# A change to a kernel

A Trainium2 kernel in raw Bass. Each change is traced through the code before it is run; then its result is given, and at the end why.

## The inputs

From the reference program:

~~~python
kernel_name = 'mk_flamingo_gated_d4_seqx_r4_c07a69'
~~~

The reference program's inputs, by name, type and shape:

~~~text
x: float32 [32, 112, 256]
ctx_1024: float32 [32, 375, 256]
mask_BxS2_bk0: bool [32, 375]
mask_BxSxS2_fk0: float32 [32, 112, 375]
mask_BxS2_bf1: bool [32, 375]
mask_BxSxS2_ik1: int32 [32, 112, 375]
g_xattn: float32 [4]
g_ffn: float32 [4]
L0_xattn_Wq: float32 [256, 256]
L0_xattn_bq: float32 [256]
L0_xattn_Wk: float32 [256, 256]
L0_xattn_bk: float32 [256]
L0_xattn_Wo: float32 [256, 256]
L0_xattn_bo: float32 [256]
L0_ffn_Wr: float32 [256, 8]
L0_ffn_norm_w: float32 [8, 256]
L0_ffn_Wg: float32 [8, 256, 512]
L0_ffn_Wu: float32 [8, 256, 512]
L0_ffn_Wd: float32 [8, 512, 256]
L0_ffn_f_norm: float32 [256]
L0_ffn_fWg: float32 [256, 128]
L0_ffn_fWu: float32 [256, 128]
L0_ffn_fWd: float32 [128, 256]
L1_ffn_ew: float32 [6, 3]
L1_ffn_act_w: float32 [6]
L1_ffn_We: float32 [20, 256, 256]
L1_ffn_be: float32 [20, 256]
L1_ffn_Wq: float32 [6, 256, 256]
L1_ffn_Wk: float32 [6, 256, 256]
L1_ffn_Wv: float32 [6, 256, 256]
L1_ffn_Wo: float32 [6, 256, 256]
L1_ffn_ln_g: float32 [256]
L1_ffn_ln_b: float32 [256]
L2_xattn_Wq: float32 [256, 256]
L2_xattn_bq: float32 [256]
L2_xattn_Wk: float32 [256, 256]
L2_xattn_bk: float32 [256]
L2_xattn_Wv: float32 [256, 256]
L2_xattn_bv: float32 [256]
L2_xattn_Wo: float32 [256, 256]
L2_xattn_bo: float32 [256]
L2_ffn_ternary_weight: int32 [256, 256]
L2_ffn_bias: float32 [256]
L2_ffn_act_scale: float32 []
L3_xattn_gamma: float32 [256]
L3_xattn_beta: float32 [256]
L3_ffn_router_w: float32 [8, 256]
L3_ffn_router_b: float32 [8]
L3_ffn_expert_weights: float32 [8, 256, 256]
~~~

## The kernel

This version passes the check below. Parts that the changes do not touch are left out, as marked.

~~~python
import concourse.bass as bass
from concourse import mybir
from itertools import count as counter
F32 = mybir.dt.float32
U32 = mybir.dt.uint32
I32 = mybir.dt.int32
U8 = mybir.dt.uint8
ALU = mybir.AluOpType
ACT = mybir.ActivationFunctionType
AX = mybir.AxisListType
B, S, D, L = 32, 112, 256, 375
P = 128
DC = D // P
KC = 3
KR = L // KC
NB = 8
ITERS = B // NB
BODY = 2 * NB
LN_EPS = 1e-5
BIG = 3e38
# ... lines 21 to 23 left out
def sem(nc, name):
    return nc.alloc_semaphore(f"{name}_{next(SERIAL)}")
def sb(nc, name, shape, dtype):
    return nc.alloc_sbuf_tensor(f"{name}_{next(SERIAL)}", shape, dtype)
def batch(t, b):
    return t[:, bass.ds(b, 1), :].rearrange("p a d -> p (a d)")
# ... lines 30 to 41 left out
        def _(sp):
            sp.wait_ge(k.stored, 16 * (B // 2))
# ... lines 44 to 128 left out
def first_attention(k, m):
    nc = k.nc
    CT, XR, AHEAD, LAG = 4, 4, 10, 3
    with nc.cleanup_on_exit():
# ... lines 133 to 140 left out
        w.ctx_t = sb(nc, "ctx_t", [P, CT, DC, L], F32)
        w.ctx_t_loaded = [sem(nc, f"ctx_t{j}_loaded") for j in range(CT)]
        begin(k, w)
        stats = sb(nc, "stats", [S, B, 6], F32)
        mean_var = sb(nc, "mean_var", [S, B, 2], F32)
        var_eps = sb(nc, "var_eps", [S, B], F32)
        rstd = sb(nc, "rstd", [S, B], F32)
        xn = sb(nc, "xn", [S, XR, D], F32)
        xn_t = sb(nc, "xn_t", [P, 2, DC, S], F32)
# ... lines 150 to 152 left out
        add = sb(nc, "add", [S, 2, L], F32)
        probs = sb(nc, "probs", [S, LAG, L], F32)
        neg_top = sb(nc, "neg_top", [S, LAG], F32)
        row_sum = sb(nc, "row_sum", [S, B], F32)
        gain = sb(nc, "gain", [S, B], F32)
        probs_t = sb(nc, "probs_t", [KR, 2, KC, S], F32)
        att_t = sb(nc, "att_t", [P, 2, DC, S], F32)
        XNT, Q, SCORE, PT, ATT, OUT = 0, 1, 2, 4, 5, 6
# ... lines 161 to 166 left out
        ctx_loaded = [sem(nc, f"ctx{j}_loaded") for j in range(NB)]
# ... lines 168 to 195 left out
                def norm_scale(g):
                    cut = slice(g * GROUP, (g + 1) * GROUP)
                    pool.wait_ge(s["mean_done"], (g + 1) * GROUP)
                    pool.tensor_scalar(var_eps[:, cut], mean_var[:, cut, 1], LN_EPS, None, ALU.add).then_inc(s["eps_added"], 1)
                    pool.wait_ge(s["eps_added"], g + 1)
                    pool.tensor_tensor(rstd[:, cut], var_eps[:, cut], k.neg_half[0:S, 0:GROUP], ALU.pow).then_inc(s["rstd_done"], 1)
# ... lines 202 to 245 left out
                def norm(j):
                    dve.wait_ge(s["rstd_done"], j // GROUP + 1)
                    dve.wait_ge(s["mean_done"], j + 1)
                    if j >= XR:
                        dve.wait_ge(s["xn_transposed"], j - XR + 1)
                    dve.tensor_scalar(xn[:, j % XR, :], batch(k.x_sb, j), mean_var[:, j, 0:1], rstd[:, j:j + 1], ALU.subtract, ALU.mult).then_inc(s["normed"], 1)
# ... lines 252 to 262 left out
                def row_gain(j):
                    cut = slice(j, j + 1)
                    dve.wait_ge(s["probs_done"], j + 1)
                    dve.reciprocal(gain[:, cut], row_sum[:, cut]).then_inc(s["inv_done"], 1)
                    dve.wait_ge(s["inv_done"], j + 1)
                    dve.tensor_scalar(gain[:, cut], gain[:, cut], k.tg[0:S, 0:1], None, ALU.mult).then_inc(s["gain_done"], 1)
                def residual(j):
                    x = batch(k.x_sb, j)
                    dve.wait_ge(s["gain_done"], j + 1)
                    dve.wait_ge(s["bias_added"], j + 1)
                    dve.wait_ge(s["out_done"], j + 1)
                    dve.scalar_tensor_tensor(x, k.ps[0:S, OUT + j % 2, 0:D], gain[:, j:j + 1], x, ALU.mult, ALU.add).then_inc(s["residual_done"], 1)
# ... lines 275 to 334 left out
                def exp(j):
                    v = j % LAG
                    act.wait_ge(s["logits_done"], j + 1)
                    act.activation(probs[:, v, :], probs[:, v, :], ACT.Exp, bias=neg_top[:, v:v + 1], scale=-1.0,
                                   accum_out=row_sum[:, j:j + 1]).then_inc(s["probs_done"], 1)
# ... lines 340 to 351 left out
                def load_ctx(j):
                    act.wait_ge(s["att_done"], j - NB + 1)
                    act.dma_start(k.ctx_sb[:, j % NB, :, :], k.inputs["ctx_1024"][j % B]).then_inc(ctx_loaded[j % NB], 16)
# ... lines 355 to 452 left out
def masked_attention(k, layer):
    nc = k.nc
    SCALE = D ** -0.5
    CT, MR, LAG, XR, AHEAD = 4, 3, 3, 4, 10
    mask_dram = k.inputs["mask_BxSxS2_fk0"] if layer == 1 else k.inputs["mask_BxSxS2_ik1"]
    with nc.cleanup_on_exit():
        mask_in = sb(nc, "mask_in", [S, MR, 2, L], F32 if layer == 1 else I32)
        ctx_t = sb(nc, "ctx_t", [P, CT, DC, L], F32)
        stats = sb(nc, "stats", [S, B, 6], F32)
        mean_var = sb(nc, "mean_var", [S, B, 2], F32)
        var_eps = sb(nc, "var_eps", [S, B], F32)
        rstd = sb(nc, "rstd", [S, B], F32)
        xn = sb(nc, "xn", [S, XR, D], F32)
        xn_t = sb(nc, "xn_t", [P, 2, DC, S], F32)
        keep = sb(nc, "keep", [S, 2, L], F32)
        add = sb(nc, "add", [S, 2, L], F32)
        kept = sb(nc, "kept", [S, 2, L], F32)
        probs = sb(nc, "probs", [S, LAG, L], F32)
        neg_top = sb(nc, "neg_top", [S, LAG], F32)
        row_sum = sb(nc, "row_sum", [S, B], F32)
        probs_t = sb(nc, "probs_t", [KR, 2, KC, S], F32)
        gain = sb(nc, "gain", [S, B], F32)
# ... lines 475 to 481 left out
        XNT, SCORE, PT, OUT = 0, 2, 4, 6
# ... lines 483 to 487 left out
        ctx_loaded = [sem(nc, f"ctx{j}_loaded") for j in range(NB)]
        ctx_t_loaded = [sem(nc, f"ctx_t{j}_loaded") for j in range(CT)]
        mask_loaded = [sem(nc, f"mask{j}_loaded") for j in range(MR)]
        with nc.Block() as block:
            @block.sync
            def _(sp):
                def load_masks(q):
                    if q >= MR:
                        sp.wait_ge(s["masks_done"], 2 * (q - MR + 1))
                    sp.dma_start(mask_in[:, q % MR, :, :], mask_dram[q, :, 0:2 * L].rearrange("s (u l) -> s u l", u=2)).then_inc(mask_loaded[q % MR], 16)
                def load_ctx_t(j):
                    if j >= CT:
                        sp.wait_ge(s["scores_done"], j - CT + 1)
                    sp.dma_start(ctx_t[:, j % CT, :, :], k.ctx_t_dram[j]).then_inc(ctx_t_loaded[j % CT], 16)
                for j in range(B):
                    if j % 2 == 0:
                        load_masks(j // 2)
                    load_ctx_t(j)
                for j in range(NB):
                    sp.wait_ge(ctx_loaded[j], 16 * (B // NB))
            @block.gpsimd
            def _(pool):
                def norm_scale(g):
                    cut = slice(g * GROUP, (g + 1) * GROUP)
                    pool.wait_ge(s["mean_done"], (g + 1) * GROUP)
                    pool.tensor_scalar(var_eps[:, cut], mean_var[:, cut, 1], LN_EPS, None, ALU.add).then_inc(s["eps_added"], 1)
                    pool.wait_ge(s["eps_added"], g + 1)
                    pool.tensor_tensor(rstd[:, cut], var_eps[:, cut], k.neg_half[0:S, 0:GROUP], ALU.pow).then_inc(s["rstd_done"], 1)
# ... lines 516 to 524 left out
                        pool.tensor_scalar(add[:, u, :], mask_in[:, j // 2 % MR, u, :], 0.0, 9e15, ALU.is_equal, ALU.mult).then_inc(s["add_done"], 1)
# ... lines 526 to 535 left out
                    pool.tensor_tensor(gain[:, cut], sum_sq[:, cut], k.neg_half[0:S, 0:1], ALU.pow).then_inc(s["gain_done"], 1)
# ... lines 537 to 547 left out
            def _(dve):
                def statistics(j):
                    dve.bn_stats(stats[:, j, :], batch(k.x_sb, j)).then_inc(s["stats_done"], 1)
                    dve.wait_ge(s["stats_done"], j + 1)
                    dve.bn_aggr(mean_var[:, j, :], stats[:, j, :]).then_inc(s["mean_done"], 1)
                def norm(j):
# ... lines 554 to 557 left out
                    dve.tensor_scalar(xn[:, j % XR, :], batch(k.x_sb, j), mean_var[:, j, 0:1], rstd[:, j:j + 1], ALU.subtract, ALU.mult).then_inc(s["normed"], 1)
                def mask_scores(j):
# ... lines 560 to 571 left out
                def row_gain(j):
                    cut = slice(j, j + 1)
                    dve.wait_ge(s["probs_done"], j + 1)
                    dve.tensor_scalar(row_sum[:, cut], row_sum[:, cut], 1e-30, None, ALU.max).then_inc(s["sum_cut"], 1)
# ... lines 576 to 578 left out
                    dve.tensor_scalar(gain[:, cut], gain[:, cut], k.tg[0:S, layer:layer + 1], None, ALU.mult).then_inc(s["gain_done"], 1)
                def residual(j):
                    x = batch(k.x_sb, j)
                    dve.wait_ge(s["gain_done"], j + 1)
                    dve.wait_ge(s["att_done"], j + 1)
                    dve.scalar_tensor_tensor(x, k.ps[0:S, OUT + j % 2, 0:D], gain[:, j:j + 1], x, ALU.mult, ALU.add).then_inc(s["residual_done"], 1)
# ... lines 585 to 602 left out
                    dve.scalar_tensor_tensor(x, o_scaled[:, j % 2, :], gain[:, j:j + 1], x, ALU.mult, ALU.add).then_inc(s["residual_done"], 1)
# ... lines 604 to 632 left out
            def _(act):
                def copy_xn(j):
# ... lines 635 to 638 left out
                    act.activation(xn_t[:, u, :, :], k.ps[:, XNT + u, 0:DC * S].rearrange("p (c q) -> p c q", c=DC), ACT.Copy,
                                   scale=-SCALE).then_inc(s["xn_t_copied"], 1)
                def exp(j):
                    v = j % LAG
                    act.wait_ge(s["logits_done"], j + 1)
                    act.activation(probs[:, v, :], probs[:, v, :], ACT.Exp, bias=neg_top[:, v:v + 1], scale=-1.0,
                                   accum_out=row_sum[:, j:j + 1]).then_inc(s["probs_done"], 1)
                def copy_probs_t(j):
# ... lines 647 to 651 left out
                def load_ctx(j):
                    act.wait_ge(s["att_done"], j - NB + 1)
                    act.dma_start(k.ctx_sb[:, j % NB, :, :], k.inputs["ctx_1024"][j % B]).then_inc(ctx_loaded[j % NB], 16)
# ... lines 655 to 668 left out
            def _(pe):
                def transpose_xn(j):
                    u = j % 2
                    pe.wait_ge(s["normed"], j + 1)
                    if j >= 2:
                        pe.wait_ge(s["xn_t_copied"], j - 1)
                    for c in range(DC):
                        mm = pe.transpose(k.ps[:, XNT + u, c * S:(c + 1) * S], xn[:, j % XR, c * P:(c + 1) * P], k.ident[0:S, 0:S])
                    mm.then_inc(s["xn_transposed"], 1)
                def scores(j):
                    u = j % 2
                    pe.wait_ge(s["xn_t_copied"], j + 1)
                    pe.wait_ge(ctx_t_loaded[j % CT], 16 * (j // CT + 1))
                    if j >= 2:
                        pe.wait_ge(s["kept_done"], j - 1)
                    for c in range(DC):
                        mm = pe.matmul(k.ps[0:S, SCORE + u, 0:L], xn_t[:, u, c, :], ctx_t[:, j % CT, c, :], start=c == 0, stop=c == DC - 1)
                    mm.then_inc(s["scores_done"], 1)
                def transpose_probs(j):
                    u = j % 2
                    pe.wait_ge(s["probs_done"], j + 1)
                    if j >= 2:
                        pe.wait_ge(s["probs_t_copied"], j - 1)
                    for r in range(KC):
                        mm = pe.transpose(k.ps[0:KR, PT + u, r * S:(r + 1) * S], probs[:, j % LAG, r:L:KC], k.ident[0:S, 0:S])
                    mm.then_inc(s["probs_transposed"], 1)
                def attend(j):
                    u = j % 2
                    if j >= NB:
                        pe.wait_ge(ctx_loaded[j % NB], 16 * (j // NB))
                    pe.wait_ge(s["probs_t_copied"], j + 1)
                    if j >= 2:
                        pe.wait_ge(s["residual_done"] if layer == 1 else s["o_centred"], j - 1)
                    for r in range(KC):
                        mm = pe.matmul(k.ps[0:S, OUT + u, 0:D], probs_t[:, u, r, :], k.ctx_sb[0:KR, j % NB, r, :], start=r == 0, stop=r == KC - 1)
                    mm.then_inc(s["att_done"], 1)
                transpose_xn(0)
                for j in range(B + LAG):
# ... lines 707 to 710 left out
                    if j < B:
                        scores(j)
                    if 0 <= j - 2 < B:
                        attend(j - 2)
E, F, F4, TOP_K, CAPACITY = 8, 512, 128, 2, 1024
FC = F // P
G = NB
GH = 2
HS = G // GH * S
ROWS = E * CAPACITY
TILES = 4
# ... lines 722 to 724 left out
def mixture_weights(k, w):
# ... lines 726 to 731 left out
    w.norm = sb(nc, "norm", [P, E, DC], F32)
# ... lines 733 to 736 left out
    w.counts = sb(nc, "counts", [S, E], F32)
    w.stats = sb(nc, "stats", [S, B, 6], F32)
    w.mean_var = sb(nc, "mean_var", [S, B, 2], F32)
    w.var_eps = sb(nc, "var_eps", [S, B], F32)
    w.rstd = sb(nc, "rstd", [S, B], F32)
    w.both_eps = sb(nc, "both_eps", [S, B], F32)
# ... lines 743 to 748 stand in the diff
    s = w.s
    cut = slice(g * G, (g + 1) * G)
    half, neg_half = k.half[0:S, 0:G], k.neg_half[0:S, 0:G]
    if part == 0:
        pool.wait_ge(s["mean_done"], (g + 1) * G)
        pool.tensor_scalar(w.both_eps[:, cut], w.mean_var[:, cut, 1], 1.0 + RMS_EPS, LN_EPS * RMS_EPS, ALU.mult, ALU.add).then_inc(s["scale_step"], 1)
        pool.wait_ge(s["scale_step"], 4 * g + 1)
        pool.tensor_tensor(w.xr_scale[:, cut], w.both_eps[:, cut], neg_half, ALU.pow).then_inc(s["xr_scales_done"], 1)
    elif part == 1:
        pool.tensor_tensor(w.root[:, cut], w.both_eps[:, cut], half, ALU.pow).then_inc(s["scale_step"], 1)
        pool.tensor_scalar(w.var_eps[:, cut], w.mean_var[:, cut, 1], LN_EPS, None, ALU.add).then_inc(s["scale_step"], 1)
    else:
        pool.wait_ge(s["scale_step"], 4 * g + 3)
        pool.tensor_tensor(w.rstd[:, cut], w.var_eps[:, cut], neg_half, ALU.pow).then_inc(s["scale_step"], 1)
        pool.wait_ge(s["scale_step"], 4 * g + 4)
        pool.tensor_tensor(w.r_inv[:, cut], w.root[:, cut], w.rstd[:, cut], ALU.mult).then_inc(s["r_invs_done"], 1)
def route_tokens(k, w):
    nc = k.nc
    GROUPS = B // G
    HJ = G // GH
    with nc.cleanup_on_exit():
# ... lines 770 to 775 left out
        probs = sb(nc, "probs", [S, G, E], F32)
        best = sb(nc, "best", [S, G, 8], F32)
        best_at = sb(nc, "best_at", [S, G, 8], U32)
        best_f = sb(nc, "best_f", [S, G, 8], F32)
        route = sb(nc, "route", [S, TOP_K, G, E], F32)
# ... lines 781 to 784 left out
        picked = sb(nc, "picked", [S, 2, TOP_K, G, E], F32)
        row_late = sb(nc, "row_late", [S, 2, TOP_K, G], F32)
        put_f = sb(nc, "put_f", [S, TOP_K, G], F32)
        put_at = sb(nc, "put_at", [S, 2, TOP_K, G], U32)
        over = sb(nc, "over", [S, G], F32)
        kept = sb(nc, "kept", [S, G], F32)
# ... lines 791 to 795 left out
        XT, GATE, UP, LOGITS, PLACES, DOWN = 0, 2, 3, 4, 5, 6
        names = ("normed transposed xt_copied logits_done logits_read exps_done best_found routes_done places_done places_read dve_step put_ready "
                 "gate_done gated_done up_done hidden_done down_done self_added added")
        s = {n: sem(nc, n) for n in names.split()}
        scattered = [sem(nc, f"scattered{g}") for g in range(GROUPS)]
        with nc.Block() as block:
            @block.sync
            def _(sp):
                for e in range(E):
                    sp.dma_start(w.wg[:, e, :, :], k.inputs["L0_ffn_Wg"][e]).then_inc(w.expert_loaded[e], 16)
                    sp.dma_start(w.wu[:, e, :, :], k.inputs["L0_ffn_Wu"][e]).then_inc(w.expert_loaded[e], 16)
                    sp.dma_start(w.wd[:, e, :, :], k.inputs["L0_ffn_Wd"][e]).then_inc(w.expert_loaded[e], 16)
            @block.gpsimd
            def _(pool):
# ... lines 810 to 818 left out
                for g in range(GROUPS):
                    pool.wait_ge(scattered[g], 16 * G * TOP_K)
            @block.vector
            def _(dve):
# ... lines 823 to 887 left out
                def set_gains(g):
                    cut = slice(g * G, (g + 1) * G)
                    tg = k.tg[0:S, 4:5]
# ... lines 891 to 1014 left out
def run_experts(k, w):
# ... lines 1016 to 1018 left out
    with nc.cleanup_on_exit():
        rows = sb(nc, "rows", [P, 2, TILES, D], F32)
# ... lines 1021 to 1029 left out
        with nc.Block() as block:
# ... lines 1031 to 1080 left out
            def _(pe):
                def transpose(u):
# ... lines 1083 to 1085 left out
                    for c in range(DC):
                        for t in range(TILES):
                            mm = pe.transpose(k.ps[:, RT + c, t * P:(t + 1) * P], rows[:, u % 2, t, c * P:(c + 1) * P], k.ident[:, :])
# ... lines 1089 to 1101 left out
                for n in range(N * FC):
# ... lines 1103 to 1112 left out
                    if n >= 2:
                        pe.wait_ge(s["hidden_done"], n - 1)
                    for c in range(DC):
                        mm = pe.matmul(k.ps[:, UP + n % 2, :], w.wu[:, e, c, f * P:(f + 1) * P], rows_t[:, u % 2, c, :], start=c == 0, stop=c == DC - 1)
                    mm.then_inc(s["up_done"], 1)
                    if f == 0 and u:
                        down(u - 1)
# ... lines 1120 to 1167 stand in the diff
PS = PAIR * S
STREAMS = NB // PAIR
HQ = HEADS // 4
NLN_EPS = 1e-6
def searched_edges():
    first = 0
    out = []
    for c in range(NODES):
        sources = min(c + 1, 5)
        start = c - sources
        out.append(((first + sources - 1, c), (first, start + 1), (first + sources // 2, start + sources // 2 + 1)))
        first += sources
    return out
def searched_weights(k, w):
# ... lines 1182 to 1184 left out
    with nc.cleanup_on_exit():
        scalars_loaded = sem(nc, "scalars_loaded")
        rows_loaded = sem(nc, "rows_loaded")
        node_loaded = [sem(nc, f"node{c}_loaded") for c in range(NODES)]
# ... lines 1189 to 1205 left out
        with nc.Block() as block:
# ... lines 1207 to 1217 left out
            def _(act):
# ... lines 1219 to 1224 left out
                for c in range(NODES):
                    act.wait_ge(node_loaded[c], 112)
                    act.activation(w.wq[:, c, :, :], we[:, c % RING, 0, :, :], ACT.Copy, scale=ew[:, 3 * c:3 * c + 1])
                    act.activation(w.wo[:, c, :, :], w.wo[:, c, :, :], ACT.Copy, scale=act_w[:, c:c + 1]).then_inc(wo_scaled, 1)
# ... lines 1229 to 1231 left out
                    act.activation(w.wv[:, c, :, :], k.ps[:, 5, :].rearrange("p (a d) -> p a d", a=DC), ACT.Copy).then_inc(products_copied, 1)
# ... lines 1233 to 1300 left out
def searched_network(k):
    nc = k.nc
    edges = searched_edges()
    with nc.cleanup_on_exit():
# ... lines 1305 to 1310 left out
        stats = sb(nc, "stats", [S, NB, 6], F32)
        mean_var = sb(nc, "mean_var", [S, NB, 2], F32)
        var_eps = sb(nc, "var_eps", [S, NB], F32)
        rstd = sb(nc, "rstd", [S, NB], F32)
# ... lines 1315 to 1322 left out
        xn = sb(nc, "xn", [S, PAIR, D], F32)
# ... lines 1324 to 1330 left out
        probs = sb(nc, "probs", [S, 2, 4, PAIR * HQ, S], F32)
        probs_t = sb(nc, "probs_t", [S, PAIR, HEADS, S], F32)
        row_sum = sb(nc, "row_sum", [S, 4, PAIR * HQ], F32)
        inv_sum = sb(nc, "inv_sum", [S, 4, PAIR * HQ], F32)
        att_t = sb(nc, "att_t", [P, DC, PS], F32)
        EVEN, ODD, SCORE, PT = 0, 1, 2, 6
        ROUND_ITEMS = NODES * STREAMS
        GROUPS = ITERS * STREAMS
# ... lines 1339 to 1359 left out
        with nc.Block() as block:
# ... lines 1361 to 1395 left out
                pool.tensor_scalar(var_eps[:, :], mean_var[:, :, 1], LN_EPS, None, ALU.add).then_inc(s["eps_added"], 1)
                pool.wait_ge(s["eps_added"], 1)
                pool.tensor_tensor(rstd[:, :], var_eps[:, :], k.neg_half[0:S, 0:NB], ALU.pow).then_inc(s["rstd_done"], 1)
# ... lines 1399 to 1404 left out
            def _(dve):
# ... lines 1406 to 1420 left out
                def subtract_top(m):
                    scores = k.ps[0:S, SCORE:SCORE + 4, 0:PAIR * HQ * S].rearrange("p r (g t) -> p r g t", t=S)
# ... lines 1423 to 1512 left out
                def exp(m):
                    act.wait_ge(s["diff_done"], m + 1)
                    act.activation(probs[:, m % 2, :, :, :], probs[:, m % 2, :, :, :], ACT.Exp, scale=HD ** -0.5).then_inc(s["probs_done"], 1)
# ... lines 1516 to 1659 left out
VW = 32
UNIT = 4
# ... lines 1662 to 1670 left out
        cut = sem(nc, "cut")
# ... lines 1672 to 1681 left out
            def _(sp):
                for t, src in zip(raw, (k.inputs["L2_xattn_Wq"], k.inputs["L2_xattn_Wk"], k.inputs["L2_xattn_Wv"], k.inputs["L2_xattn_Wo"])):
                    sp.dma_start(t[:, :, :], src).then_inc(loaded, 16)
                for j in range(2):
                    sp.dma_start(w.ctx_t[:, j, :, :], k.ctx_t_dram[j]).then_inc(w.ctx_t_loaded[j], 16)
                sp.dma_start(w.pad[:, :], k.inputs["mask_BxS2_bf1"].rearrange("(a b) k -> a (b k)", a=1).partition_broadcast(S)).then_inc(w.pad_loaded, 16)
            @block.scalar
            def _(act):
                act.dma_start(w.bq[:, :], (k.inputs["L2_xattn_bq"])).then_inc(columns_loaded, 16)
                act.dma_start(w.bk[:, :], (k.inputs["L2_xattn_bk"])).then_inc(columns_loaded, 16)
                act.dma_start(bv[:, :], (k.inputs["L2_xattn_bv"])).then_inc(columns_loaded, 16)
                act.dma_start(w.gbo[:, :], row(k.inputs["L2_xattn_bo"]).partition_broadcast(S)).then_inc(columns_loaded, 16)
# ... lines 1694 to 1734 left out
def many_headed_attention(k):
    nc = k.nc
    with nc.cleanup_on_exit():
# ... lines 1738 to 1745 left out
        w.ctx_t = sb(nc, "ctx_t", [P, 2, DC, L], F32)
        w.ctx_t_loaded = [sem(nc, f"ctx_t{j}_loaded") for j in range(2)]
        w.pad_loaded = sem(nc, "pad_loaded")
        many_headed_weights(k, w)
        stats = sb(nc, "stats", [S, 2, 6], F32)
        mean_var = sb(nc, "mean_var", [S, 2, 2], F32)
        var_eps = sb(nc, "var_eps", [S, 2], F32)
        rstd = sb(nc, "rstd", [S, 2], F32)
        xn = sb(nc, "xn", [S, 2, D], F32)
        xn_t = sb(nc, "xn_t", [P, DC, S], F32)
# ... lines 1756 to 1758 left out
        add = sb(nc, "add", [S, 2, L], F32)
        probs = sb(nc, "probs", [S, 3, UNIT, L], F32)
        neg_top = sb(nc, "neg_top", [S, 3, UNIT], F32)
        probs_t = sb(nc, "probs_t", [KR, 2, UNIT, KC, S], F32)
# ... lines 1763 to 1766 left out
        SCORE, PT, ATT, SMALL = 0, 4, 6, 7
# ... lines 1768 to 1775 left out
            def _(sp):
                for j in range(2, B):
                    sp.wait_ge(s["v2_done"], j - 1)
                    sp.dma_start(w.ctx_t[:, j % 2, :, :], k.ctx_t_dram[j]).then_inc(w.ctx_t_loaded[j % 2], 16)
# ... lines 1780 to 1786 left out
                    pool.tensor_scalar(var_eps[:, u:u + 1], mean_var[:, u, 1:2], LN_EPS, None, ALU.add).then_inc(s["eps_added"], 1)
                    pool.wait_ge(s["eps_added"], j + 1)
                    pool.tensor_tensor(rstd[:, u:u + 1], var_eps[:, u:u + 1], k.neg_half[0:S, 0:1], ALU.pow).then_inc(s["rstd_done"], 1)
# ... lines 1790 to 1792 left out
                    pool.tensor_scalar(xn[:, u, :], x, mean_var[:, u, 0:1], rstd[:, u:u + 1], ALU.subtract, ALU.mult).then_inc(s["normed"], 1)
# ... lines 1794 to 1842 left out
                def residual(j):
                    x = batch(k.x_sb, j)
                    dve.wait_ge(s["bias_added"], j + 1)
                    dve.wait_ge(s["out_done"], j + 1)
                    dve.scalar_tensor_tensor(x, k.ps[0:S, SMALL, 0:D], k.tg[0:S, 2:3], x, ALU.mult, ALU.add).then_inc(s["residual_done"], 1)
# ... lines 1848 to 1867 left out
                def exp(n, half):
                    u = n % 3
                    for h in range(2 * half, 2 * half + 2):
                        act.wait_ge(s["logits_done"], UNIT * n + h + 1)
                        act.activation(probs[:, u, h, :], probs[:, u, h, :], ACT.Exp, bias=neg_top[:, u, h:h + 1], scale=-1.0).then_inc(s["probs_done"], 1)
# ... lines 1873 to 1877 left out
                def copy_xn(j):
                    act.wait_ge(s["xn_transposed"], j + 1)
                    act.activation(xn_t[:, :, :], k.ps[:, SMALL, D:D + DC * S].rearrange("p (a t) -> p a t", a=DC), ACT.Copy).then_inc(s["xn_t_copied"], 1)
# ... lines 1881 to 1972 left out
                def transpose_xn(j):
                    pe.wait_ge(s["normed"], j + 1)
                    for a in range(DC):
                        mm = pe.transpose(k.ps[:, SMALL, D + a * S:D + (a + 1) * S], xn[:, j % 2, a * P:(a + 1) * P], k.ident[0:S, 0:S])
                    mm.then_inc(s["xn_transposed"], 1)
# ... lines 1978 to 2047 left out
def ternary_layer(k):
    nc = k.nc
    PAIRS = B // 2
    AHEAD = 6
    GROUPS = ((0, 2), (2, 6), (6, 11), (11, 16))
    XT, OUT, OUTS, W = 0, 2, 4, 7
# ... lines 2054 to 2076 left out
            def _(sp):
                sp.dma_start(ternary_i[:, :, :], k.inputs["L2_ffn_ternary_weight"]).then_inc(s["weights_loaded"], 16)
                sp.dma_start(scale[:, :], row(k.inputs["L2_ffn_act_scale"]).partition_broadcast(P)).then_inc(s["rows_loaded"], 16)
                for u in range(2):
                    sp.dma_start(bias[:, u * D:(u + 1) * D], row(k.inputs["L2_ffn_bias"])).then_inc(s["rows_loaded"], 16)
# ... lines 2082 to 2115 left out
                def statistics(p):
                    for j in (2 * p, 2 * p + 1):
                        dve.bn_stats(stats[:, j, :], k.x_sb[:, j, :]).then_inc(s["stats_done"], 1)
# ... lines 2119 to 2139 left out
                def residual(p):
                    x = k.x_sb[:, 2 * p:2 * p + 2, :]
                    dve.wait_ge(s["out_done"], p + 1)
                    dve.scalar_tensor_tensor(x, k.ps[0:S, OUT + p % OUTS, :].rearrange("p (u d) -> p u d", u=2), k.tg[0:S, 6:7], x,
                                             ALU.mult, ALU.add).then_inc(s["residual_done"], 1)
# ... lines 2145 to 2209 left out
def routed_layer(k):
    nc = k.nc
    with nc.cleanup_on_exit():
# ... lines 2213 to 2225 left out
                def _(sp):
                    for e in range(E3):
                        sp.dma_start(we[:, :, e, :], k.inputs["L3_ffn_expert_weights"][e]).then_inc(experts_loaded, 16)
                @block.scalar
                def _(act):
                    act.dma_start(rw[:, :], k.inputs["L3_ffn_router_w"]).then_inc(router_loaded, 16)
                    act.dma_start(rb[:, :], row(k.inputs["L3_ffn_router_b"]).partition_broadcast(S)).then_inc(router_loaded, 16)
                    act.wait_ge(router_loaded, 32)
                @block.gpsimd
                def _(pool):
                    pool.iota(iota_i[:, :], pattern=[[1, E3]], base=0, channel_multiplier=0).then_inc(iota_ready, 1)
                @block.vector
                def _(dve):
                    dve.wait_ge(iota_ready, 1)
                    dve.tensor_copy(iota[:, :], iota_i[:, :])
                    dve.wait_ge(transposed, 1)
                    dve.tensor_copy(rw_t[:, :, :], k.ps[:, 0, 0:DC * E3].rearrange("p (c e) -> p c e", c=DC))
                @block.tensor
                def _(pe):
                    pe.wait_ge(router_loaded, 32)
                    for c in range(DC):
                        mm = pe.transpose(k.ps[:, 0, c * E3:(c + 1) * E3], rw[:, c * P:(c + 1) * P], k.ident[0:E3, 0:E3])
                    mm.then_inc(transposed, 1)
        stats = sb(nc, "stats", [S, B, 6], F32)
        mean_var = sb(nc, "mean_var", [S, B, 2], F32)
        var_eps = sb(nc, "var_eps", [S, B], F32)
        rstd = sb(nc, "rstd", [S, B], F32)
        xn = sb(nc, "xn", [S, 2, D], F32)
        xn_t = sb(nc, "xn_t", [P, B, DC, S], F32)
# ... lines 2255 to 2258 left out
        probs = sb(nc, "probs", [S, B, E3], F32)
# ... lines 2260 to 2265 left out
        gain = sb(nc, "gain", [S, B], F32)
        XT, LOGITS, Y, YB = 0, 2, 3, 5
# ... lines 2268 to 2272 left out
        with nc.Block() as block:
            @block.sync
            def _(sp):
                for j in range(0, B, 2):
                    sp.wait_ge(s["added"], E3 * (j + 2))
                    sp.dma_start(k.out[j:j + 2].rearrange("b s d -> s b d"), k.x_sb[:, j:j + 2, :]).then_inc(k.stored, 16)
# ... lines 2279 to 2287 left out
            def _(dve):
# ... lines 2289 to 2295 left out
                def statistics(j):
                    dve.bn_stats(stats[:, j, :], batch(k.x_sb, j)).then_inc(s["stats_done"], 1)
                    if j:
                        dve.wait_ge(s["stats_done"], j)
                        dve.bn_aggr(mean_var[:, j - 1, :], stats[:, j - 1, :]).then_inc(s["mean_done"], 1)
# ... lines 2301 to 2303 left out
                def norm(j):
# ... lines 2305 to 2343 left out
                def scale(g):
# ... lines 2345 to 2413 left out
            def _(pe):
                def transpose(j):
                    pe.wait_ge(s["normed"], j + 1)
# ... lines 2417 to 2421 left out
                def route(j):
# ... lines 2423 to 2428 left out
                    mm.then_inc(s["logits_done"], 1)
                def experts(j):
                    for e in range(0, E3, TWO):
                        for u in range(2):
                            at = (j // 2 * (E3 // TWO) + e // TWO) * 2 + u
                            if at >= YB:
                                before = at - YB
                                pair, w = divmod(before, E3)
                                pe.wait_ge(s["added"], pair * E3 * 2 + (w // 2 * TWO + TWO - 1) * 2 + w % 2 + 1)
# ... lines 2438 to 2458 left out
def build(nc, k):
    k.nc = nc
    with nc.cleanup_on_exit(), nc.allow_non_contiguous_dma(reason="bias vectors as columns"):
        k.x_sb = sb(nc, "x_sb", [S, B, D], F32)
        k.ctx_sb = sb(nc, "ctx_sb", [P, NB, KC, D], F32)
        k.ident = sb(nc, "ident", [P, P], F32)
        k.tri = sb(nc, "tri", [P, P], F32)
        k.ones = sb(nc, "ones", [P, P], F32)
        k.neg_half = sb(nc, "neg_half", [P, 16], F32)
        k.half = sb(nc, "half", [P, 16], F32)
        k.gates = sb(nc, "gates", [P, 8], F32)
        k.tg = sb(nc, "tg", [P, 8], F32)
        k.queue = nc.dram_tensor("queue", (ROWS, D), F32).ap()
        k.outputs = nc.dram_tensor("outputs", (ROWS, D), F32).ap()
# ... lines 2473 to 2475 left out
        k.x_loaded = [sem(nc, f"x{j}_loaded") for j in range(NB)]
        k.ctx_first = [sem(nc, f"ctx_first{j}") for j in range(NB)]
        k.pad_loaded = sem(nc, "pad_loaded")
        k.x_rest_loaded = sem(nc, "x_rest_loaded")
        k.queue_zeroed = sem(nc, "queue_zeroed")
        k.ps = nc.alloc_psum_tensor("ps", [P, 8, 512], F32)
        with nc.cleanup_on_exit():
            w = Fields()
# ... lines 2484 to 2490 stand in the diff
        masked_attention(k, 3)
        routed_layer(k)
        finish(k)
_INS = ["x", "ctx_1024", "mask_BxS2_bk0", "mask_BxSxS2_fk0", "mask_BxS2_bf1", "mask_BxSxS2_ik1", "g_xattn", "g_ffn",
        "L0_xattn_Wq", "L0_xattn_bq", "L0_xattn_Wk", "L0_xattn_bk", "L0_xattn_Wo", "L0_xattn_bo",
        "L0_ffn_Wr", "L0_ffn_norm_w", "L0_ffn_Wg", "L0_ffn_Wu", "L0_ffn_Wd", "L0_ffn_f_norm", "L0_ffn_fWg", "L0_ffn_fWu", "L0_ffn_fWd",
        "L1_ffn_ew", "L1_ffn_act_w", "L1_ffn_We", "L1_ffn_be", "L1_ffn_Wq", "L1_ffn_Wk", "L1_ffn_Wv", "L1_ffn_Wo", "L1_ffn_ln_g", "L1_ffn_ln_b",
# ... lines 2498 to 2504 left out
_MASKS = {"mask_BxSxS2_fk0", "mask_BxSxS2_ik1"}
ROW = 768
def _arranged(_np, name, a):
# ... lines 2508 to 2511 left out
    elif name in _MASKS:
        a = a.reshape(B // 2, 2, S, L).transpose(0, 2, 1, 3).reshape(B // 2, S, 2 * L)
        a = _np.pad(a, ((0, 0), (0, 0), (0, ROW - 2 * L)))
    elif name == "ctx_1024":
        a = _np.pad(a.reshape(B, KR, KC, D), ((0, 0), (0, P - KR), (0, 0), (0, 0)))
# ... lines 2517 to 2519 left out
def kernel(**inputs):
# ... lines 2521 to 2534 left out
    ctx_t = _np.asarray(inputs["ctx_1024"]).transpose(0, 2, 1).reshape(B, DC, P, L).transpose(0, 2, 1, 3).reshape(B, P, DC * L)
    ctx_t = _np.ascontiguousarray(_np.pad(ctx_t, ((0, 0), (0, 0), (0, ROW - DC * L))))
# ... lines 2537 to 2543 left out
~~~

## The check

Each version is built for the chip and then run in the instruction-level simulator with its race detector on. The run must end, and the outputs must be finite and agree with the reference within bounds. A version can fail by a data race, a semaphore race, a deadlock, NaN or inf, wrong values, a read of memory that it has not written, or a refusal by the build. The simulator fills memory that was never written with NaN and refuses most reads of bytes that still belong to an earlier tile.

## Change 1, to the kernel above

~~~diff
--- before.py
+++ after.py
@@ -743,6 +743,8 @@
     w.r_inv = sb(nc, "r_inv", [S, B], F32)
     w.root = sb(nc, "root", [S, B], F32)
     w.xr_scale = sb(nc, "xr_scale", [S, B], F32)
+    w.fetch_at = sb(nc, "fetch_at", [S, TOP_K, B], U32)
+    w.coef = sb(nc, "coef", [S, TOP_K, B], F32)
     names = "shared_loaded norms_loaded iota_ready tables_done gate_scaled up_scaled stats_done mean_done scale_step xr_scales_done r_invs_done"
     w.s = {n: sem(nc, n) for n in names.split()}
 def token_scales(k, w, pool, g, part):
@@ -1120,48 +1122,267 @@
                     if f == 1 and u + 1 < N:
                         transpose(u + 1)
                 down(N - 1)
-def add_outputs(k, w):
+def gathered_attention(k, w):
     nc = k.nc
+    SCALE = D ** -0.5
+    CT, MR, LAG, XR, FR = 4, 3, 3, 4, 5
+    ADD_LEAD, FETCH_LEAD = 9, 12
+    GROUPS = ((0, 1), (1, 4)) + tuple((j, j + 4) for j in range(4, B, 4))
+    group_of = [g for g, (j0, j1) in enumerate(GROUPS) for _ in range(j0, j1)]
+    mask_dram = k.inputs["mask_BxSxS2_fk0"]
     with nc.cleanup_on_exit():
-        fetch = sb(nc, "fetch", [S, TOP_K, G], U32)
-        coef = sb(nc, "coef", [S, TOP_K, G], F32)
-        fetched = sb(nc, "fetched", [S, TOP_K, G, D], F32)
-        with nc.Fori(0, B // G) as it, nc.cleanup_on_exit():
-            s = {n: sem(nc, n) for n in ("fetch_ready", "coef_ready", "added")}
-            in_sb = [sem(nc, f"rows{j}_in_sb") for j in range(G)]
-            first = it * G
-            with nc.Block() as block:
-                @block.vector
-                def _(dve):
-                    dve.tensor_copy(fetch[:, :, :], w.fetch_at[:, :, bass.ds(first, G)]).then_inc(s["fetch_ready"], 1)
-                    dve.tensor_copy(coef[:, :, :], w.coef[:, :, bass.ds(first, G)]).then_inc(s["coef_ready"], 1)
-                    dve.wait_ge(s["coef_ready"], 1)
-                    for j in range(G):
-                        x = batch(k.x_sb, first + j)
-                        dve.wait_ge(in_sb[j], 16 * TOP_K)
-                        for r in range(TOP_K):
-                            if r:
-                                dve.wait_ge(s["added"], TOP_K * j + r)
-                            dve.scalar_tensor_tensor(x, fetched[:, r, j, :], coef[:, r, j:j + 1], x, ALU.mult, ALU.add).then_inc(s["added"], 1)
-                @block.gpsimd
-                def _(pool):
-                    pool.wait_ge(s["fetch_ready"], 1)
-                    for j in range(G):
-                        for r in range(TOP_K):
-                            pool.indirect_dma_start(fetched[:, r, j, :], None, k.outputs[:, :],
-                                                    bass.IndirectOffsetOnAxis(ap=fetch[:, r, j:j + 1], axis=0)).then_inc(in_sb[j], 16)
+        mask_in = sb(nc, "mask_in", [S, MR, 2, L], F32)
+        ctx_t = sb(nc, "ctx_t", [P, CT, DC, L], F32)
+        fetched = sb(nc, "fetched", [S, FR, TOP_K, D], F32)
+        minus_one = sb(nc, "minus_one", [S, 1], F32)
+        stats = sb(nc, "stats", [S, B, 6], F32)
+        mean_var = sb(nc, "mean_var", [S, B, 2], F32)
+        var_eps = sb(nc, "var_eps", [S, B], F32)
+        rstd = sb(nc, "rstd", [S, B], F32)
+        xn = sb(nc, "xn", [S, XR, D], F32)
+        xn_t = sb(nc, "xn_t", [P, 2, DC, S], F32)
+        keep = sb(nc, "keep", [S, 2, L], F32)
+        add = sb(nc, "add", [S, 2, L], F32)
+        kept = sb(nc, "kept", [S, 2, L], F32)
+        probs = sb(nc, "probs", [S, LAG, L], F32)
+        neg_top = sb(nc, "neg_top", [S, LAG], F32)
+        row_sum = sb(nc, "row_sum", [S, B], F32)
+        probs_t = sb(nc, "probs_t", [KR, 2, KC, S], F32)
+        gain = sb(nc, "gain", [S, B], F32)
+        XNT, SCORE, PT, OUT = 0, 2, 4, 6
+        names = ("one_ready added stats_done mean_done eps_added rstd_done normed xn_transposed xn_t_copied scores_done keep_done add_done "
+                 "kept_done logits_done probs_done probs_transposed probs_t_copied att_done sum_cut gain_done residual_done")
+        s = {n: sem(nc, n) for n in names.split()}
+        fetch_loaded = [sem(nc, f"fetch{j}_loaded") for j in range(FR)]
+        ctx_loaded = [sem(nc, f"ctx{j}_loaded") for j in range(NB)]
+        ctx_t_loaded = [sem(nc, f"ctx_t{j}_loaded") for j in range(CT)]
+        mask_loaded = [sem(nc, f"mask{j}_loaded") for j in range(MR)]
+        with nc.Block() as block:
+            @block.sync
+            def _(sp):
+                def load_masks(q):
+                    if q >= MR:
+                        sp.wait_ge(s["keep_done"], 2 * (q - MR + 1))
+                        sp.wait_ge(s["add_done"], 2 * (q - MR + 1))
+                    sp.dma_start(mask_in[:, q % MR, :, :], mask_dram[q, :, 0:2 * L].rearrange("s (u l) -> s u l", u=2)).then_inc(mask_loaded[q % MR], 16)
+                def load_ctx_t(j):
+                    if j >= CT:
+                        sp.wait_ge(s["scores_done"], j - CT + 1)
+                    sp.dma_start(ctx_t[:, j % CT, :, :], k.ctx_t_dram[j]).then_inc(ctx_t_loaded[j % CT], 16)
+                def load_ctx(j):
+                    sp.wait_ge(s["att_done"], j - NB + 1)
+                    sp.dma_start(k.ctx_sb[:, j % NB, :, :], k.inputs["ctx_1024"][j % B]).then_inc(ctx_loaded[j % NB], 16)
+                for j in range(B + NB):
+                    if j % 2 == 0 and j < B:
+                        load_masks(j // 2)
+                    if j < B:
+                        load_ctx_t(j)
+                    if j >= NB:
+                        load_ctx(j)
+                for j in range(NB):
+                    sp.wait_ge(ctx_loaded[j], 16 * (B // NB))
+            @block.gpsimd
+            def _(pool):
+                def fetch(j):
+                    if j >= FR:
+                        pool.wait_ge(s["added"], TOP_K * (j - FR + 1))
+                    for r in range(TOP_K):
+                        pool.indirect_dma_start(fetched[:, j % FR, r, :], None, k.outputs[:, :],
+                                                bass.IndirectOffsetOnAxis(ap=w.fetch_at[:, r, j:j + 1], axis=0)).then_inc(fetch_loaded[j % FR], 16)
+                def norm_scale(g):
+                    j0, j1 = GROUPS[g]
+                    cut = slice(j0, j1)
+                    pool.wait_ge(s["mean_done"], j1)
+                    pool.tensor_scalar(var_eps[:, cut], mean_var[:, cut, 1], LN_EPS, None, ALU.add).then_inc(s["eps_added"], 1)
+                    pool.wait_ge(s["eps_added"], g + 1)
+                    pool.tensor_tensor(rstd[:, cut], var_eps[:, cut], k.neg_half[0:S, 0:j1 - j0], ALU.pow).then_inc(s["rstd_done"], 1)
+                def keep_mask(j):
+                    u = j % 2
+                    pool.wait_ge(mask_loaded[j // 2 % MR], 16 * (j // 2 // MR + 1))
+                    if j >= 2:
+                        pool.wait_ge(s["kept_done"], j - 1)
+                    pool.tensor_scalar(keep[:, u, :], mask_in[:, j // 2 % MR, u, :], -1.0, None, ALU.is_ge).then_inc(s["keep_done"], 1)
+                fetch(0)
+                fetch(1)
+                norm_scale(0)
+                fetch(2)
+                fetch(3)
+                keep_mask(0)
+                norm_scale(1)
+                for j in range(4, 8):
+                    fetch(j)
+                norm_scale(2)
+                for j in range(8, FETCH_LEAD):
+                    fetch(j)
+                for j in range(B):
+                    if j + 1 < B:
+                        keep_mask(j + 1)
+                    if j % 4 == 3 and j + 9 < B:
+                        norm_scale(group_of[j + 9])
+                    if j + FETCH_LEAD < B:
+                        fetch(j + FETCH_LEAD)
+            @block.vector
+            def _(dve):
+                def add_fetched(j):
+                    x = batch(k.x_sb, j)
+                    dve.wait_ge(fetch_loaded[j % FR], 16 * TOP_K * (j // FR + 1))
+                    for r in range(TOP_K):
+                        if r:
+                            dve.wait_ge(s["added"], TOP_K * j + r)
+                        dve.scalar_tensor_tensor(x, fetched[:, j % FR, r, :], w.coef[:, r, j:j + 1], x, ALU.mult, ALU.add).then_inc(s["added"], 1)
+                def statistics(j):
+                    dve.wait_ge(s["added"], TOP_K * (j + 1))
+                    dve.bn_stats(stats[:, j, :], batch(k.x_sb, j)).then_inc(s["stats_done"], 1)
+                    dve.wait_ge(s["stats_done"], j + 1)
+                    dve.bn_aggr(mean_var[:, j, :], stats[:, j, :]).then_inc(s["mean_done"], 1)
+                def norm(j):
+                    dve.wait_ge(s["rstd_done"], group_of[j] + 1)
+                    dve.wait_ge(s["mean_done"], j + 1)
+                    if j >= XR:
+                        dve.wait_ge(s["xn_transposed"], j - XR + 1)
+                    dve.tensor_scalar(xn[:, j % XR, :], batch(k.x_sb, j), mean_var[:, j, 0:1], rstd[:, j:j + 1], ALU.subtract, ALU.mult).then_inc(s["normed"], 1)
+                def mask_scores(j):
+                    u, v = j % 2, j % LAG
+                    dve.wait_ge(s["scores_done"], j + 1)
+                    dve.wait_ge(s["keep_done"], j + 1)
+                    if j >= 2:
+                        dve.wait_ge(s["logits_done"], j - 1)
+                    dve.scalar_tensor_tensor(kept[:, u, :], k.ps[0:S, SCORE + u, 0:L], -1.0, keep[:, u, :], ALU.add, ALU.mult).then_inc(s["kept_done"], 1)
+                    dve.wait_ge(s["kept_done"], j + 1)
+                    dve.wait_ge(s["add_done"], j + 1)
+                    if j >= LAG:
+                        dve.wait_ge(s["probs_transposed"], j - LAG + 1)
+                    dve.tensor_tensor_reduce(out=probs[:, v, :], in0=kept[:, u, :], in1=add[:, u, :], scale=1.0, scalar=BIG,
+                                             op0=ALU.add, op1=ALU.min, accum_out=neg_top[:, v:v + 1]).then_inc(s["logits_done"], 1)
+                def row_gain(j):
+                    cut = slice(j, j + 1)
+                    dve.wait_ge(s["probs_done"], j + 1)
+                    dve.tensor_scalar(row_sum[:, cut], row_sum[:, cut], 1e-30, None, ALU.max).then_inc(s["sum_cut"], 1)
+                    dve.wait_ge(s["sum_cut"], j + 1)
+                    dve.reciprocal(gain[:, cut], row_sum[:, cut]).then_inc(s["gain_done"], 1)
+                def residual(j):
+                    x = batch(k.x_sb, j)
+                    dve.wait_ge(s["gain_done"], j + 1)
+                    dve.wait_ge(s["att_done"], j + 1)
+                    dve.scalar_tensor_tensor(x, k.ps[0:S, OUT + j % 2, 0:D], gain[:, j:j + 1], x, ALU.mult, ALU.add).then_inc(s["residual_done"], 1)
+                dve.memset(minus_one[:, :], -1.0).then_inc(s["one_ready"], 1)
+                for j in range(4):
+                    add_fetched(j)
+                    statistics(j)
+                    if j == 1:
+                        norm(0)
+                for j in range(1, XR):
+                    norm(j)
+                for j in range(4, ADD_LEAD):
+                    add_fetched(j)
+                    statistics(j)
+                for j in range(B + LAG + 1):
+                    if j < B:
+                        mask_scores(j)
+                    if 0 <= j - LAG + 1 < B:
+                        row_gain(j - LAG + 1)
+                    if 0 <= j - LAG < B:
+                        residual(j - LAG)
+                    if j + XR < B:
+                        norm(j + XR)
+                    if j + ADD_LEAD < B:
+                        add_fetched(j + ADD_LEAD)
+                        statistics(j + ADD_LEAD)
+            @block.scalar
+            def _(act):
+                def add_mask(j):
+                    u = j % 2
+                    act.wait_ge(mask_loaded[j // 2 % MR], 16 * (j // 2 // MR + 1))
+                    if j >= 2:
+                        act.wait_ge(s["logits_done"], j - 1)
+                    act.activation(add[:, u, :], mask_in[:, j // 2 % MR, u, :], ACT.Relu, bias=minus_one[:, :], scale=-1.0).then_inc(s["add_done"], 1)
+                def copy_xn(j):
+                    u = j % 2
+                    act.wait_ge(s["xn_transposed"], j + 1)
+                    if j >= 2:
+                        act.wait_ge(s["scores_done"], j - 1)
+                    act.activation(xn_t[:, u, :, :], k.ps[:, XNT + u, 0:DC * S].rearrange("p (c q) -> p c q", c=DC), ACT.Copy,
+                                   scale=-SCALE).then_inc(s["xn_t_copied"], 1)
+                def exp(j):
+                    v = j % LAG
+                    act.wait_ge(s["logits_done"], j + 1)
+                    act.activation(probs[:, v, :], probs[:, v, :], ACT.Exp, bias=neg_top[:, v:v + 1], scale=-1.0,
+                                   accum_out=row_sum[:, j:j + 1]).then_inc(s["probs_done"], 1)
+                def copy_probs_t(j):
+                    u = j % 2
+                    act.wait_ge(s["probs_transposed"], j + 1)
+                    if j >= 2:
+                        act.wait_ge(s["att_done"], j - 1)
+                    act.activation(probs_t[:, u, :, :], k.ps[0:KR, PT + u, 0:KC * S].rearrange("p (c q) -> p c q", c=KC), ACT.Copy,
+                                   scale=k.tg[0:KR, 1:2]).then_inc(s["probs_t_copied"], 1)
+                act.wait_ge(s["one_ready"], 1)
+                add_mask(0)
+                copy_xn(0)
+                for j in range(B + LAG):
+                    if j + 1 < B:
+                        copy_xn(j + 1)
+                    if 0 <= j - 2 < B:
+                        copy_probs_t(j - 2)
+                    if j + 1 < B:
+                        add_mask(j + 1)
+                    if j < B:
+                        exp(j)
+            @block.tensor
+            def _(pe):
+                def transpose_xn(j):
+                    u = j % 2
+                    pe.wait_ge(s["normed"], j + 1)
+                    if j >= 2:
+                        pe.wait_ge(s["xn_t_copied"], j - 1)
+                    for c in range(DC):
+                        mm = pe.transpose(k.ps[:, XNT + u, c * S:(c + 1) * S], xn[:, j % XR, c * P:(c + 1) * P], k.ident[0:S, 0:S])
+                    mm.then_inc(s["xn_transposed"], 1)
+                def scores(j):
+                    u = j % 2
+                    pe.wait_ge(s["xn_t_copied"], j + 1)
+                    pe.wait_ge(ctx_t_loaded[j % CT], 16 * (j // CT + 1))
+                    if j >= 2:
+                        pe.wait_ge(s["kept_done"], j - 1)
+                    for c in range(DC):
+                        mm = pe.matmul(k.ps[0:S, SCORE + u, 0:L], xn_t[:, u, c, :], ctx_t[:, j % CT, c, :], start=c == 0, stop=c == DC - 1)
+                    mm.then_inc(s["scores_done"], 1)
+                def transpose_probs(j):
+                    u = j % 2
+                    pe.wait_ge(s["probs_done"], j + 1)
+                    if j >= 2:
+                        pe.wait_ge(s["probs_t_copied"], j - 1)
+                    for r in range(KC):
+                        mm = pe.transpose(k.ps[0:KR, PT + u, r * S:(r + 1) * S], probs[:, j % LAG, r:L:KC], k.ident[0:S, 0:S])
+                    mm.then_inc(s["probs_transposed"], 1)
+                def attend(j):
+                    u = j % 2
+                    if j >= NB:
+                        pe.wait_ge(ctx_loaded[j % NB], 16 * (j // NB))
+                    pe.wait_ge(s["probs_t_copied"], j + 1)
+                    if j >= 2:
+                        pe.wait_ge(s["residual_done"], j - 1)
+                    for r in range(KC):
+                        mm = pe.matmul(k.ps[0:S, OUT + u, 0:D], probs_t[:, u, r, :], k.ctx_sb[0:KR, j % NB, r, :], start=r == 0, stop=r == KC - 1)
+                    mm.then_inc(s["att_done"], 1)
+                transpose_xn(0)
+                for j in range(B + LAG):
+                    if j + 1 < B:
+                        transpose_xn(j + 1)
+                    if 0 <= j - 2 < B:
+                        transpose_probs(j - 2)
+                    if j < B:
+                        scores(j)
+                    if 0 <= j - 2 < B:
+                        attend(j - 2)
 def mixture_of_experts(k, w):
     nc = k.nc
     with nc.cleanup_on_exit():
         w.wg = sb(nc, "wg", [P, E, DC, F], F32)
         w.wu = sb(nc, "wu", [P, E, DC, F], F32)
         w.wd = sb(nc, "wd", [P, E, FC, D], F32)
-        w.fetch_at = sb(nc, "fetch_at", [S, TOP_K, B], U32)
-        w.coef = sb(nc, "coef", [S, TOP_K, B], F32)
         w.expert_loaded = [sem(nc, f"expert{e}_loaded") for e in range(E)]
         route_tokens(k, w)
         run_experts(k, w)
-        add_outputs(k, w)
 NODES, HEADS, HD = 6, 8, D // 8
 EDGES = 20
 PAIR = 2
@@ -2484,7 +2705,7 @@
             mixture_weights(k, w)
             first_attention(k, w)
             mixture_of_experts(k, w)
-        masked_attention(k, 1)
+            gathered_attention(k, w)
         searched_network(k)
         many_headed_attention(k)
         ternary_layer(k)
~~~

### Trace

1. Hunks in order.
 - Hunk 1: `w.fetch_at` and `w.coef` are allocated in `mixture_weights` instead of `mixture_of_experts`.
 - Hunk 2: `add_outputs` becomes `gathered_attention`. It brings a five-slot `fetched` ring, new mask handling (`keep` on Pool, `add` on ScalarE), the gate moved into `copy_probs_t`, `load_ctx` moved to SP, and uneven normalisation `GROUPS`. PSUM banks are XNT 0–1, SCORE 2–3, PT 4–5, OUT 6–7. The two allocations and the `add_outputs` call leave `mixture_of_experts`.
 - Hunk 3: `gathered_attention(k, w)` replaces `masked_attention(k, 1)`, inside the scope that holds `w`.

2. Moved allocations. `mixture_weights(k, w)` is called before `mixture_of_experts`, so both names exist when routing fills them. The writers stand in left-out lines. The reads are `ap=w.fetch_at[:, r, j:j + 1]` and `w.coef[:, r, j:j + 1]`, both [112, 1] uint32 or fp32 as before. The names and shapes match.

3. Space. The new scope, per partition: mask_in 9000, ctx_t 12000, fetched 10240, xn 4096, xn_t 1792, keep, add and kept 9000, probs 4500, probs_t 2688, and statistics and gains about 1.5 KB. That is about 55 KB. `wg`, `wu` and `wd` take 3 × 32768 = 98304 bytes in `mixture_of_experts` and are freed before it. The earlier peak therefore exceeds the new one, and space closes.

4. Fetch ring. Each token increments `fetch_loaded[j % 5]` twice by 16. DVE waits for `16 * TOP_K * (j // FR + 1)`: 32 for j = 0, 64 for j = 5, 224 for j = 31. Pool refills slot j % 5 only after `added >= 2 * (j - 4)`; for j = 5 that is 2, which means both reads of token 0 have finished. Every wait is for the full count with nothing later in flight on that semaphore. This satisfies the Trainium skill's DMA page, which says that only the full increment shows that all data landed. The ring closes.

5. Masks. `keep` is `mask >= -1` and `add` is `Relu(-mask - 1)`. For an additive mask of 0 or a large negative, kept positions give -score - 1 and masked ones give -mask - 1, a common shift that softmax ignores. The mask values are not printed. `load_masks(3)` waits for `keep_done >= 2` and `add_done >= 2`, so both readers of slot 0 have finished. `minus_one` is written before `one_ready`, which ScalarE awaits.

6. Gate. `scale=k.tg[0:KR, 1:2]` reads partitions 0–124, whereas the printed uses of `k.tg` stop at S = 112. `tg` is allocated with P rows, but its fill is left out, so nothing is concluded. A [P, 1] scale with `ACT.Copy` is a form already used in `searched_weights`.

7. Groups, by hand. `GROUPS = ((0, 1), (1, 4)) + tuple((j, j + 4) for j in range(4, B, 4))` gives index 0 = (0,1), 1 = (1,4), 2 = (4,8), 3 = (8,12), 4 = (12,16), up to 8 = (28,32). `group_of[4..7]` is 2, `group_of[8..11]` is 3, `group_of[12]` is 4.

8. Pool prologue. `fetch(0)` and `fetch(1)` need no wait. `norm_scale(0)` needs `mean_done >= 1`, which DVE gives after token 0. Next come fetches 2 and 3, `keep_mask(0)`, and `norm_scale(1)`, which needs `mean_done >= 4`. DVE runs tokens 0–3, and its `norm(0)` at j = 1 needs `rstd_done >= 1`, already available. `fetch(7)` needs `added >= 6`, available. `norm_scale(2)` needs `mean_done >= 8`; tokens 4–7 have been fetched and DVE adds them in `range(4, ADD_LEAD)`. After it, `eps_added` = 3 and `rstd_done` = 3. Fetches 8–11 need `added` 8, 10, 12 and 14, and DVE can reach 16 before it needs token 8. No cycle so far.

9. Pool main loop. j = 0: `keep_mask(1)`, then `fetch(12)`, which needs `added >= 16`. j = 1: `keep_mask(2)` needs `kept_done >= 1`, then `fetch(13)` needs 18. j = 2: `keep_mask(3)`, then `fetch(14)` needs 20, given by token 9 in DVE's j = 0 trip. j = 3: `keep_mask(4)`, then `if j % 4 == 3 and j + 9 < B: norm_scale(group_of[j + 9])`. Here j + 9 = 12, so the call is `norm_scale(4)`. Which call handles group 3? The prologue calls 0, 1 and 2; the loop's calls use tokens 12, 16, 20, 24 and 28, which are groups 4–8. No call handles group 3, tokens 8–11.

10. Consequence on Pool. `norm_scale(4)` first waits `pool.wait_ge(s["mean_done"], j1)` with j1 = 16. Even beyond that, its own increment would bring `eps_added` only to 4, while it waits for `g + 1` = 5. Nothing else increments `eps_added`.

11. Consequence on DVE. Before the main loop it has statistics for tokens 0–8. Trips 0–3 perform `norm(4)` to `norm(7)`, needing `rstd_done >= 3`, and add tokens 9–12, so `mean_done` is 13. In trip 4, `mask_scores(4)` needs `keep_done >= 5`, given by `keep_mask(4)` ahead of Pool's stalled call. `row_gain(2)` and `residual(1)` can finish. Then `norm(8)` executes `dve.wait_ge(s["rstd_done"], group_of[j] + 1)`, which is 4. `rstd_done` is 3. The statistics of tokens 13–15 come later on DVE's queue, so Pool's 16 is never met.

12. Could anything supply the missing counts? `rstd_done` is incremented only at the end of `norm_scale`, and `mean_done` only by DVE's `statistics`. DVE waits for Pool and Pool waits for DVE; both waits are fixed by program order, so timing cannot avoid them.

13. Remaining places. `tensor_tensor_reduce` overwrites `probs` and `neg_top` slot v only after `probs_transposed >= j - 2`, which follows the exp of j - 3. `attend` rewrites its bank after `residual_done >= j - 1`; `scores` rewrites its bank after `kept_done >= j - 1`. `probs_t` is rewritten after `att_done >= j - 1`. SP's `load_ctx(8)` waits for `att_done >= 1`. These close, and no race is met ahead of the stall.

14. Ranking. The unseen mask values and the fill of `tg` rows 112–124 remain only possible concerns. The skipped group is certain on every schedule: Pool will stand in `norm_scale(4)` and DVE in `norm(8)`, and the forecast is a hang in `gathered_attention`.

Verdict before the run: it deadlocks (chance of passing: 3 in 100).

### Result

The version deadlocked.

~~~text
DeadlockException: Deadlock detected!
simulate(): machine quiescent with 9 timeline(s) still parked — deadlock:
  Core 0: DVE waits for PL, PL waits for DVE.
  Core 0: DVE is stuck at I-6542 (EventSemaphore, just before kernel.py:1243): rstd_done_266 (Sem136) is 3 and must be >= 4. PL I-6135 (TensorTensor, kernel.py:1198) would add 1, but comes 1 instruction after I-6133, where PL is stuck; 4 more instructions would add to it.
  Core 0: PL is stuck at I-6133 (TensorScalarPtr, kernel.py:1196): mean_done_264 (Sem134) is 13 and must be >= 16. DVE I-6551 (BNStatsAggregate, kernel.py:1237) would add 1, but comes 5 instructions after I-6542, where DVE is stuck; 18 more instructions would add to it.
  Core 0: ACT is stuck at I-7272 (Activation, kernel.py:1309): logits_done_274 (Sem144) is 5 and must be >= 6. DVE I-38306 (ISA, kernel.py:1255) would add 1, but comes 10 instructions after I-6542, where DVE is stuck; 26 more instructions would add to it.
  Core 0: PE is stuck at I-7666 (EventSemaphore, just before kernel.py:1365): probs_t_copied_277 (Sem147) is 4 and must be >= 5. ACT I-7278 (Activation, kernel.py:1316) would add 1, but comes 4 instructions after I-7272, where ACT is stuck; 27 more instructions would add to it.
  Core 0: SP is stuck at I-5861 (EventSemaphore, just before kernel.py:1167): keep_
~~~

## Trying a fix

Step 9 found it: group 3 is never scaled. Hence DVE's norm(8) finds rstd_done_266 at 3, needing 4, while Pool's norm_scale(4) finds mean_done_264 at 13, needing 16. Using j + 5 in both lines calls groups 3 to 8 once each; adding only group 3 would leave Pool waiting too early.

~~~diff
--- before.py
+++ after.py
@@ -1218,6 +1218,6 @@
                     if j + 1 < B:
                         keep_mask(j + 1)
-                    if j % 4 == 3 and j + 9 < B:
-                        norm_scale(group_of[j + 9])
+                    if j % 4 == 3 and j + 5 < B:
+                        norm_scale(group_of[j + 5])
                     if j + FETCH_LEAD < B:
                         fetch(j + FETCH_LEAD)
~~~

Pool trip 3 needs mean_done 12, supplied in DVE trip 2 with keep_mask(3) already issued, and norm(8) follows in trip 4. The same margins hold through trip 23, group 8, so eps_added ends at 9. No space or semaphore count changes. The remaining risk is a fault hidden by the hang: left-out rows of tg, unseen mask values or the later layers. Chance of passing: 88 in 100.

The patched version passed the check.

The pass confirms that the changed lead ends the hang and that the simulator's outputs agree within bounds; it was not run on a chip. The patch cures the fault: each of the nine groups is now scaled once, and no line with a wait is added or removed; the sixth loop call only issues the two waits of `norm_scale` once more. It gives up no part of the change, since the nine-trip lead could not be reached. No other printed loop has these uneven groups. The left-out fill of `k.tg` and the mask values are still not shown.

## Why change 1 failed

The deciding rule comes from the code: a counting wait is met only if enough increments can be issued and completed without first passing that wait, whether on its own engine or through another. The lead of a producer's call therefore has to stay within what the consumer can finish before it needs the result. Before the change `masked_attention` cut its groups evenly by `GROUP`; its calling loop is left out, so what protected the order there is seen only in its passing run. A chip would hang too (not run); the Trainium skill's page on debugging hangs names unsatisfiable semaphore waits as a usual cause.

The trace in hindsight. Step 9 decided it by listing the groups called; steps 10 and 11 followed the counts to the two stalled waits. Step 9's five loop calls agree with the message, which gives the stalled call's increment and "4 more instructions would add to it".

Step 2 rested on left-out writers, step 5 on unprinted mask values and step 6 on the left-out fill of `k.tg`. The failing run stopped before any output was compared, so it settled no values. The patched version passed with those lines unchanged, which settles them for the simulator's check only.

To carry over. When a prologue handles some groups and a loop continues with a lead, list every group index that each calls, and confirm that together they call every group the consumer waits for, that the loop's first call is the next group, and that each call's wait is reachable before the consumer blocks.
